# A change to a kernel

A Trainium2 kernel in Tile. Each change is traced through the code before it is run; then its result is given, and at the end why.

## The inputs

From the reference program:

~~~python
kernel_name = 'mk_conv_preact_d2_conv_nchw512_53fb84'
~~~

The reference program's inputs, by name, type and shape:

~~~text
x: float32 [8, 512, 64, 64]
L0_conv_w_q: float32 [512, 512]
L0_conv_w_off1: float32 [64]
L0_conv_b_off1: float32 [64]
L0_conv_w_off2: float32 [2, 64]
L0_conv_w_kv: float32 [1024, 512]
L0_conv_w_out: float32 [512, 512]
L0_conv_b_out: float32 [512]
L1_conv_conv_w: float32 [32, 512]
L1_conv_conv_b: float32 [32]
L1_conv_dw_w: float32 [32, 1, 3, 3]
L1_conv_dw_b: float32 [32]
L1_conv_fc1_w: float32 [256, 1024]
L1_conv_fc1_b: float32 [256]
L1_conv_fc2_w: float32 [1024, 256]
L1_conv_fc2_b: float32 [1024]
L1_conv_de_w: float32 [32, 1, 3, 3]
L1_conv_de_b: float32 [32]
L1_conv_out_w: float32 [512, 32]
L1_conv_out_b: float32 [512]
~~~

## The kernel

This version passes the check below. Parts that the changes do not touch are left out, as marked.

~~~python
from contextlib import ExitStack
import concourse.bass as bass
import concourse.tile as tile
from concourse import mybir
from concourse._compat import with_exitstack
from concourse.masks import make_identity
F32 = mybir.dt.float32
I32 = mybir.dt.int32
AF = mybir.ActivationFunctionType
ALU = mybir.AluOpType
AX = mybir.AxisListType
PSUM = bass.MemoryType.PSUM
DRAM = bass.MemoryType.DRAM
P = 128
B = 8
C = 512
NCC = C // P
HW = 64
N = HW * HW
TP = 512
NT = N // TP
NQ = TP // P
HEADS = 8
DH = 64
NK = 256
SCALE = 0.125
OFF_SCALE = 4.0
CB = 32
ROWS = 16
NB = NK + 32
EPS = 1e-5
V_WOFF1, V_BOFF1, V_BOUT, V_CONVB = 0, 1, 2, 6
V_DWW, V_DWB, V_DEW, V_DEB, V_OUTB, V_FC1B, V_OFF2 = 7, 16, 17, 26, 27, 31, 33
V_N = 37
K_GRP, K_BASE, K_GRPNO = 0, 128, 160
K_N = 176
LOGIT_MAX = 60.0
# ... lines 38 to 53 left out
):
# ... lines 55 to 57 left out
    cpool = ctx.enter_context(tc.tile_pool(name="cpool", bufs=1))
    t2 = ctx.enter_context(tc.tile_pool(name="t2", bufs=2))
    gp = ctx.enter_context(tc.tile_pool(name="gp", bufs=2))
    small = ctx.enter_context(tc.tile_pool(name="small", bufs=1))
    ps_s = ctx.enter_context(tc.tile_pool(name="ps_s", bufs=2, space=PSUM))
    ps_a = ctx.enter_context(tc.tile_pool(name="ps_a", bufs=1, space=PSUM))
    ps_mm = ctx.enter_context(tc.tile_pool(name="ps_mm", bufs=2, space=PSUM))
    dpool = ctx.enter_context(tc.tile_pool(name="dpool", bufs=2, space=DRAM))
    regions = [cpool.tile([P, NCC, N], F32, name=f"image{j}") for j in range(2)]
    spares = [cpool.tile([P, NCC, TP], F32, name=f"spare{j}") for j in range(2)]
    wbuf = cpool.tile([P, NCC, TP], F32, name="wbuf")
    wflat = wbuf.rearrange("p a n -> p (a n)")
    wout = cpool.tile([P, NCC, C], F32, name="wout")
    kt = cpool.tile([P, NCC, NK], F32, name="kt")
    vt = cpool.tile([P, 2, C], F32, name="vt")
    convw = cpool.tile([P, NCC, CB], F32, name="convw")
    outw = cpool.tile([P, C], F32, name="outw")
    fc2b = cpool.tile([P, NB], F32, name="fc2b")
    place = {b: b for b in range(B)}
    region = {b: b % 2 for b in range(B)}
    def spot(b, k):
        j = region[b]
        k %= NT + 1
        return spares[j] if k == 0 else regions[j][:, :, (k - 1) * TP : k * TP]
    def x_tile(b, t):
        return spot(b, t + 1)
    def q_tile(b, t):
        return spot(b, t)
    def out_tile(b, t):
        return spot(b, t - 1)
    ident = cpool.tile([P, P], F32, name="ident")
    make_identity(nc, ident)
    cst = cpool.tile([P, K_N], F32, name="cst")
    nc.sync.dma_start(cst, consts)
    vec = cpool.tile([P, V_N], F32, name="vec")
    nc.sync.dma_start(vec, vecs)
    nhalf = cpool.tile([P, NCC], F32, name="nhalf")
    nc.vector.memset(nhalf, -0.5)
    sel = cpool.tile([P, 2, CB], F32, name="sel")
# ... lines 97 to 99 left out
    es4 = [cpool.tile([P, 2, TP], F32, name=f"es{i}") for i in range(4)]
    free_es = list(es4)
    fold = cpool.tile([P, CB], F32, name="fold")
# ... lines 103 to 105 left out
    bounds = cpool.tile([P, B, NCC], F32, name="bounds")
    def load_wq():
        nc.sync.dma_start(wbuf, w_qT.rearrange("(cc p) o -> p cc o", p=P))
    def load_wkv(part):
        wv = w_kvT.rearrange("(cc p) o -> p cc o", p=P)
        nc.sync.dma_start(wbuf, wv[:, :, part * C : (part + 1) * C])
    def load_weights_late():
        nc.sync.dma_start(convw, conv_wT.rearrange("(cc p) o -> p cc o", p=P))
        nc.sync.dma_start(outw, out_wT)
        nc.sync.dma_start(fc2b, fc2_bias)
    def load_wout():
        nc.sync.dma_start(wout, w_outT.rearrange("(cc p) o -> p cc o", p=P))
    def col(k, n=1):
        return vec[:, k : k + n]
    def drain(*gens):
        for gen in gens:
            for _ in gen:
                pass
    def new_stats(which, b):
        return small.tile([P, NCC, NT, 6], F32, tag=f"st{which}", name=f"st{which}_{b}")
    def group_stats(st, which, b):
        nm = f"{which}_{b}"
        mv = small.tile([P, NCC, 2], F32, tag="mv", name=f"mv{nm}")
        for cc in range(NCC):
            nc.vector.bn_aggr(mv[:, cc, :], st[:, cc].rearrange("p t s -> p (t s)"))
        mean, var = mv[:, :, 0], mv[:, :, 1]
        yield None
        gps = ps_mm.tile([P, TP], F32, tag="mm", name=f"gps{nm}")
        nc.tensor.matmul(gps[:, :NCC], cst[:, K_GRP : K_GRP + P], mean, start=True, stop=True)
        gs = small.tile([P, 2, NCC], F32, tag=f"gs{which}", name=f"gs{nm}")
        nc.vector.tensor_copy(gs[:, 0], gps[:, :NCC])
        dv = small.tile([P, NCC], F32, tag="dv", name=f"dv{nm}")
# ... lines 138 to 140 left out
        yield None
        gps2 = ps_mm.tile([P, TP], F32, tag="mm", name=f"gpsb{nm}")
        nc.tensor.matmul(gps2[:, :NCC], cst[:, K_GRP : K_GRP + P], dv, start=True, stop=True)
        ve = small.tile([P, NCC], F32, tag="ve", name=f"ve{nm}")
        nc.vector.tensor_scalar_add(ve, gps2[:, :NCC], EPS)
        nc.gpsimd.tensor_tensor(gs[:, 1], ve, nhalf, ALU.pow)
        return gs
    LATE = 0.01
    offset_in = {}
    both_pools = ((t2, "t2"), (gp, "g"))
    def load_x(b, order=range(NT), queue=nc.sync):
        for t in order:
            queue.dma_start(x_tile(b, t), xs[place[b]][:, :, t * TP : (t + 1) * TP])
    def norm_x(b, st, order=range(NT)):
        for t in order:
            for cc in range(NCC):
                nc.vector.bn_stats(st[:, cc, t, :], x_tile(b, t)[:, cc, :])
                yield None
    def quarters(a):
        h = C // 2
        return [[a[:, 2 * i : 2 * i + 2, h * j : h * (j + 1)] for j in range(2)] for i in range(2)]
    def norm_q(b, st, norms):
        gs = yield from group_stats(st, 0, b)
        shift = small.tile([P, NCC], F32, tag="shift", name=f"shift_{b}")
        def normalise(t, cc):
            xc, scale = x_tile(b, t)[:, cc, :], gs[:, 1, cc : cc + 1]
            if t < 2:
                (nc.vector, nc.gpsimd)[t].tensor_scalar(
                    xc, xc, gs[:, 0, cc : cc + 1], scale, ALU.subtract, ALU.mult
                )
            else:
                nc.scalar.activation(
                    xc, xc, AF.Identity, bias=shift[:, cc : cc + 1], scale=scale
                )
        norms[b] = normalise
# ... lines 176 to 181 left out
    def project_q(b, normalise, mq, qd, pools, sums, aside=None):
        qd_px = qd.rearrange("(g h p j) d -> h p g (j d)", g=HEADS, p=P, j=2)
        s1, s2, s4, t1, t2_, first = sums
        offset_in[b] = [first, small.tile([P, TP], F32, tag="rb", name=f"qs_{b}")]
        (w11, w21), (w12, w22) = quarters(wbuf)
        V = nc.vector
        def of_weights(n):
            if b == 1:
                return
            if n == 1:
                V.tensor_add(s1, w21, w22)
            elif n == 2:
                V.tensor_sub(s2, s1, w11)
            elif n == 3:
                V.tensor_sub(w21, w11, w21)
            else:
                V.tensor_sub(s4, w12, s2)
        def of_tile(t, n):
            (x11, x12), (x21, x22) = quarters(x_tile(b, t))
            if n == 1:
                V.tensor_sub(t1, x12, x11)
            elif n == 2:
                V.tensor_sub(t2_, x22, t1)
            elif n == 3:
                V.tensor_sub(x12, x22, x12)
            else:
                V.tensor_sub(x21, x21, t2_)
        def product(bank, w, xh):
            for o in range(2):
                for k in range(2):
                    nc.tensor.matmul(
                        bank[:, o * 2 * P : (o + 1) * 2 * P],
                        w[:, k, o * P : (o + 1) * P],
                        xh[:, k, :],
                        start=(k == 0),
                        stop=(k == 1),
                    )
            return bank.rearrange("p (o n) -> p o n", o=2)
        def largest(t, i):
            if mq is not None:
                V.tensor_reduce(
                    mq[:, t, 2 * i : 2 * i + 2],
                    q_tile(b, t)[:, 2 * i : 2 * i + 2, :],
                    axis=AX.X,
                    op=ALU.max,
                    apply_absolute_value=True,
                )
        def activate(t):
            h, i = divmod(t, 4)
            o = offset_in[b][h].rearrange("p (c i r k) -> p c i r k", c=NCC, i=4, k=16)
            nc.scalar.activation(
                o[:, :, i],
                q_tile(b, t).rearrange("p c (r a k b) -> p c r a k b", r=2, a=4, b=4)[
                    :, :, :, 0, :, 0
                ],
                AF.Gelu,
                bias=col(V_BOFF1),
                scale=col(V_WOFF1),
            )
        def one_bank(t, n):
            return ps_mm.tile([P, TP], F32, tag="mm", name=f"pq_{b}_{t}_{n}")
        def two_banks(t, n):
            two = ps_s.tile([P, 2, TP], F32, tag="s", name=f"pq_{b}_{t}_{n}")
            return two[:, 0, :], two[:, 1, :]
        def by_pixel(t, k, bank=(ps_a, "pa")):
            h, ch = divmod(k, 2)
            px = q_tile(b, t)[:, :, 2 * P * h : 2 * P * (h + 1)].rearrange(
                "p c (n j) -> p c j n", j=2
            )
            pt = bank[0].tile([P, 2, 2 * P], F32, tag=bank[1], name=f"pqt_{b}_{t}_{k}")
            for j in range(2):
                for i in range(2):
                    nc.tensor.transpose(
                        pt[:, j, i * P : (i + 1) * P], px[:, 2 * ch + i, j, :], ident
                    )
            pool, tag = pools[k % len(pools)]
            qr = pool.tile([P, C], F32, tag=tag, name=f"qr_{b}_{t}_{k}")
            qr_out = qr.rearrange("p (g j d) -> p j g d", j=2, d=DH)
            qr_in = pt.rearrange("p j (g d) -> p j g d", d=DH)
            if t == NT - 1:
                nc.vector.tensor_copy(qr_out, qr_in)
            else:
                nc.scalar.copy(qr_out, qr_in)
            nc.sync.dma_start(
                qd_px[2 * t + h, :, 4 * ch : 4 * ch + 4, :],
                qr.rearrange("p (g m) -> p g m", g=4),
            )
# ... lines 269 to 271 left out
        for t in range(NT):
            (x11, x12), (x21, x22) = quarters(x_tile(b, t))
            (q11, q12), (q21, q22) = quarters(q_tile(b, t))
            def pixels(k):
                if t:
                    by_pixel(t - 1, k)
                if t + 2 < NT:
                    normalise(t + 2, k)
# ... lines 280 to 301 left out
            V.tensor_add(q22, q12, p7)
            if aside and t in (3, 4):
                largest(2, t - 3)
            yield 2.5
            p5 = product(one_bank(t, 3), s1, t1)
            pixels(2)
            V.tensor_add(q12, q12, p5)
            if t + 1 < NT:
                of_tile(t + 1, 1)
                of_tile(t + 1, 2)
# ... lines 312 to 315 left out
            V.tensor_add(q22, q22, p5)
            if t + 1 < NT:
                of_tile(t + 1, 3)
            yield 2.5
            p3 = product(one_bank(t, 4), s4, x22)
            V.tensor_add(q12, q12, p3)
            if t == 2 and aside:
                aside()
            elif t + 1 < NT:
                largest(t, 0)
                largest(t, 1)
            yield 2
        activate(NT - 1)
        yield LATE
        for k, bank in (
            (0, (ps_a, "pa")),
            (1, (ps_mm, "mm")),
            (3, (ps_a, "pn")),
            (2, (ps_mm, "mm")),
        ):
            by_pixel(NT - 1, k, bank)
            yield 0.64
        largest(NT - 1, 0)
        largest(NT - 1, 1)
    def free_of(b):
        return spot(b, NT)
    def feats_of(b):
        return free_of(b)[:, 2:4, :].rearrange("p a (c k) -> p a c k", c=2)
    def sample(b, qd):
        free, feats = free_of(b), feats_of(b)
        po = ps_mm.tile([P, TP], F32, tag="mm", name=f"po_{b}")
        for h in range(2):
            for hp in range(NCC):
                k = h * 16 + hp * 4
                nc.tensor.matmul(
                    po[:, k : k + 4],
                    offset_in[b][h][:, hp * P : (hp + 1) * P],
                    col(V_OFF2, 4),
                    start=True,
                    stop=True,
                )
        pos = small.tile([P, 32], F32, tag="pos", name=f"pos_{b}")
# ... lines 358 to 362 left out
        nc.vector.tensor_scalar(pos, pos, 2.0 / 15.0, -1.0, ALU.mult, ALU.add)
        nc.vector.tensor_scalar(pos, pos, 1.0, float(HW), ALU.add, ALU.mult)
        nc.vector.tensor_scalar(pos, pos, -1.0, 0.5, ALU.add, ALU.mult)
        ci = small.tile([P, 32], I32, tag="ci", name=f"ci_{b}")
        nc.vector.tensor_copy(ci, pos)
        lo = small.tile([P, 32], F32, tag="lo", name=f"lo_{b}")
        wgt = small.tile([P, 2, 32], F32, tag="wgt", name=f"wgt_{b}")
        nc.vector.tensor_copy(lo, ci)
        nc.vector.tensor_tensor(wgt[:, 0, :], lo, pos, ALU.is_gt)
        nc.vector.tensor_sub(lo, lo, wgt[:, 0, :])
        nc.vector.tensor_scalar(lo, lo, 0.0, float(HW - 2), ALU.max, ALU.min)
        nc.vector.tensor_sub(wgt[:, 0, :], pos, lo)
        nc.vector.tensor_scalar_add(wgt[:, 1, :], wgt[:, 0, :], -1.0)
        nc.vector.scalar_tensor_tensor(wgt, wgt, -1.0, wgt, ALU.mult, ALU.max)
        nc.vector.tensor_scalar(wgt, wgt, -1.0, 1.0, ALU.mult, ALU.add)
        nc.vector.tensor_scalar_max(wgt, wgt, 0.0)
        lov = lo.rearrange("p (hg a) -> p hg a", a=2)
        wgtv = wgt.rearrange("p k (hg a) -> p k hg a", a=2)
        rowf = small.tile([P, 2, 16], F32, tag="rowf", name=f"rowf_{b}")
        wt = small.tile([P, 2, 16, 2], F32, tag="wt", name=f"wt_{b}")
        nc.vector.scalar_tensor_tensor(
            rowf[:, 0, :], cst[:, K_GRPNO : K_GRPNO + 16], float(N), lov[:, :, 0], ALU.mult, ALU.add
        )
        nc.vector.scalar_tensor_tensor(
            rowf[:, 0, :], lov[:, :, 1], float(HW), rowf[:, 0, :], ALU.mult, ALU.add
        )
        nc.vector.tensor_scalar_add(rowf[:, 1, :], rowf[:, 0, :], float(HW))
        for ky in range(2):
            for kx in range(2):
                nc.vector.tensor_mul(wt[:, ky, :, kx], wgtv[:, ky, :, 1], wgtv[:, kx, :, 0])
        row = small.tile([P, 2, 16], I32, tag="row", name=f"row_{b}")
        nc.vector.tensor_copy(row, rowf)
        held = []
        acc = [free[:, h, :].rearrange("p (g d) -> p g d", d=DH) for h in range(2)]
        def weigh(h, half, ky, g):
            i = h * HEADS + 4 * half
            w = wt[:, ky, i : i + 4, :].unsqueeze(3).to_broadcast([P, 4, 2, DH])
            a = acc[h][:, 4 * half : 4 * half + 4, :]
            nc.vector.tensor_mul(g, g, w)
            if ky == 0:
                nc.vector.tensor_add(a, g[:, :, 0, :], g[:, :, 1, :])
            else:
                nc.vector.tensor_add(a, a, g[:, :, 0, :])
                nc.vector.tensor_add(a, a, g[:, :, 1, :])
        def to_channels(h):
            pt = ps_mm.tile([P, TP], F32, tag="mm", name=f"pf_{b}_{h}")
            for cc in range(NCC):
                nc.tensor.transpose(
                    pt[:, cc * P : (cc + 1) * P],
                    acc[h][:, 2 * cc : 2 * cc + 2, :].rearrange("p g d -> p (g d)"),
                    ident,
                )
            nc.scalar.copy(
                feats[:, :, :, h * P : (h + 1) * P],
                pt.rearrange("p (a c k) -> p a c k", a=2, c=2),
            )
        steps = [(h, half, ky) for h in range(2) for half in range(2) for ky in range(2)]
        for slot in range(2 * len(steps) + 4):
# ... lines 421 to 425 left out
            if n < len(steps):
                h, half, ky = steps[n]
                if not odd:
                    held.append(gp.tile([P, 4, 2, DH], F32, tag="g", name=f"g_{b}_{n}"))
# ... lines 430 to 438 left out
    def project_k(b, mq, w=None):
        feats = feats_of(b)
        for oc in range(NCC):
            pk = ps_mm.tile([P, TP], F32, tag="mm", name=f"pk_{b}_{oc}")
            for cc in range(NCC):
                nc.tensor.matmul(
                    pk[:, :NK],
                    (w[cc // 2][:, cc % 2] if w else wbuf[:, cc])[:, oc * P : (oc + 1) * P],
                    feats[:, cc // 2, cc % 2, :],
                    start=(cc == 0),
                    stop=(cc == NCC - 1),
                )
            nc.scalar.mul(kt[:, oc, :], pk[:, :NK], SCALE)
        if w is None:
            load_wkv(1)
        if mq is not None:
            mk = small.tile([P, 2, NCC], F32, tag="mk", name=f"mk_{b}")
            nc.vector.tensor_reduce(
                mk[:, 0, :], kt, axis=AX.X, op=ALU.max, apply_absolute_value=True
            )
            nc.vector.tensor_reduce(
                mk[:, 1, :], mq.rearrange("p t c -> p c t"), axis=AX.X, op=ALU.max
            )
            nc.vector.tensor_mul(bounds[:, b, :], mk[:, 0, :], mk[:, 1, :])
    def project_v(b, w=None):
        feats = feats_of(b)
        for h in range(2):
            pv = ps_mm.tile([P, TP], F32, tag="mm", name=f"pv_{b}_{h}")
            for cc in range(NCC):
                nc.tensor.matmul(
                    pv,
                    feats[:, cc // 2, cc % 2, h * P : (h + 1) * P],
                    w[cc // 2][:, cc % 2] if w else wbuf[:, cc, :],
                    start=(cc == 0),
                    stop=(cc == NCC - 1),
                )
            nc.scalar.copy(vt[:, h, :], pv)
    exps, sums = {}, {}
    def logits(b, t, hp):
        qt = q_tile(b, t)
        es = exps[b, t, hp] = []
        for kc in range(2):
            ps = ps_s.tile([P, 2, TP], F32, tag="s", name=f"ps_{b}_{t}_{hp}_{kc}")
            for a in range(2):
                r = DH * a
                for k in (0, DH):
                    nc.tensor.matmul(
                        ps[k : k + DH, a, :],
                        kt[r : r + DH, hp, kc * P + k : kc * P + k + DH],
                        qt[r : r + DH, hp, :],
                        start=True,
                        stop=True,
                    )
            e = free_es.pop(0)
            nc.scalar.activation(e, ps, AF.Exp)
            es.append(e)
    def weighted_values(b, t, hp):
        es = exps.pop((b, t, hp))
        pa = ps_a.tile([P, TP], F32, tag="pa", name=f"pa_{b}_{t}_{hp}")
# ... lines 498 to 509 left out
    def add_exps(b, t, hp):
        es = sums[b, t, hp]
        nc.vector.tensor_add(es[0], es[0], es[1])
        free_es.append(es[1])
    denominators, unscaled = {}, []
    def sum_exps(b, t, hp):
        if hp == 1:
            denominators[b, t] = ps_a.tile([P, TP], F32, tag="pn", name=f"pn_{b}_{t}")
        pn = denominators[b, t]
        for i in range(2):
            e = sums.pop((b, t, hp - 1 + i))[0]
            for a in range(2):
                j = 2 * a + i
                nc.tensor.matmul(
                    pn[j * CB : (j + 1) * CB, :],
                    sel[:, hp // 2, :],
                    e[:, a, :],
                    start=(hp == 1),
                    stop=(hp == NCC - 1),
                )
            free_es.append(e)
    def invert(b, t, hp):
        if hp == NCC - 1:
            rn = small.tile([P, TP], F32, tag="rn", name=f"rn_{b}_{t}")
            nc.vector.reciprocal(rn, denominators.pop((b, t)))
            for a in range(2):
                for i in range(2):
                    to, fr = DH * a + CB * (1 - i) + 2 * i, DH * a + CB * i + 2 * i
                    nc.sync.dma_start(rn[to : to + 2, :], rn[fr : fr + 2, :])
            unscaled.extend((b, t, k, rn) for k in range(NCC))
    def scale_two():
        for _ in range(min(2, len(unscaled))):
            b, t, hp, rn = unscaled.pop(0)
            rb = small.tile([P, TP], F32, tag="rb", name=f"rb_{b}_{t}_{hp}")
            nc.vector.stream_shuffle(rb, rn, [2 * (hp % 2) + hp // 2] * 32)
            ao = q_tile(b, t)[:, hp, :]
            nc.vector.tensor_mul(ao, ao, rb)
    def load_residual(b, t, oc, n=1):
        nc.sync.dma_start(
            out_tile(b, t)[:, oc : oc + n, :],
            xs[place[b]][:, oc : oc + n, t * TP : (t + 1) * TP],
        )
    def project_out(b, t, oc, st, between=None):
        ao, xt = q_tile(b, t), out_tile(b, t)
        pp = ps_mm.tile([P, TP], F32, tag="mm", name=f"pp_{b}_{t}_{oc}")
        for hp in range(NCC):
            for r in (0, DH):
                nc.tensor.matmul(
                    pp[r : r + DH, :],
                    wout[:, hp, oc * P + r : oc * P + r + DH],
                    ao[:, hp, :],
                    start=(hp == 0),
                    stop=(hp == NCC - 1),
                )
            if between:
                between(hp)
        nc.vector.scalar_tensor_tensor(
            xt[:, oc, :], pp, col(V_BOUT + oc), xt[:, oc, :], ALU.add, ALU.add
        )
        nc.vector.bn_stats(st[:, oc, t, :], xt[:, oc, :])
    def store(b, t):
        nc.sync.dma_start(outs[place[b]][:, :, t * TP : (t + 1) * TP], out_tile(b, t))
    def attention_max(b, t):
        qt = q_tile(b, t)
        for hp in range(NCC):
            pa = ps_a.tile([P, TP], F32, tag="pa", name=f"pa_{b}_{t}_{hp}")
            for a in range(2):
                hd, r = 2 * hp + a, DH * a
                nm = f"{b}_{t}_{hd}"
                ps = ps_s.tile([P, NQ, NK], F32, tag="s", name=f"ps_{nm}")
# ... lines 580 to 587 left out
                sm = small.tile([P, 2, NQ], F32, tag="sm", name=f"sm_{nm}")
# ... lines 589 to 600 left out
                for kc in range(2):
                    pt = ps_mm.tile([P, TP], F32, tag="mm", name=f"pe_{nm}_{kc}")
# ... lines 603 to 606 left out
                    et = t2.tile([P, TP], F32, tag="t2", name=f"et_{nm}_{kc}")
# ... lines 608 to 616 left out
    def convolve(b, py, cw, h, cc):
        for rb in range(4):
            nc.tensor.matmul(
                py[rb * CB : (rb + 1) * CB, :],
                cw[:, cc, :],
                out_tile(b, 2 * rb + h)[:, cc, :],
                start=(cc == 0),
                stop=(cc == NCC - 1),
            )
    def convolve_mean(pb, cw, gs, cc):
        for rb in range(4):
            nc.tensor.matmul(
                pb[rb * CB : (rb + 1) * CB, :],
                cw[:, cc, :],
                gs[:, 0, cc : cc + 1],
                start=(cc == 0),
                stop=(cc == NCC - 1),
            )
    def last_tile(b, st):
        t, nm = NT - 1, f"last_{b}"
        mv = small.tile([P, NCC, 2], F32, tag="mv", name=f"mv_{nm}")
        gs = small.tile([P, 2, NCC], F32, tag="gs1", name=f"gs_{nm}")
        dv = small.tile([P, NCC], F32, tag="dv", name=f"dv_{nm}")
        ve = small.tile([P, NCC], F32, tag="ve", name=f"ve_{nm}")
        cw = small.tile([P, NCC, CB], F32, tag="cw", name=f"cw_{nm}")
        gps = [ps_a.tile([P, TP], F32, tag=tag, name=f"{tag}_{nm}") for tag in ("pa", "pn")]
        group = cst[:, K_GRP : K_GRP + P]
        def mean(cc):
            c = slice(cc, cc + 1)
            nc.vector.bn_aggr(mv[:, cc, :], st[:, cc].rearrange("p t s -> p (t s)"))
            nc.tensor.matmul(gps[0][:, c], group, mv[:, cc, 0:1], start=True, stop=True)
            nc.vector.tensor_copy(gs[:, 0, c], gps[0][:, c])
            nc.vector.tensor_sub(dv[:, c], mv[:, cc, 0:1], gs[:, 0, c])
            nc.vector.tensor_mul(dv[:, c], dv[:, c], dv[:, c])
            nc.vector.tensor_add(dv[:, c], dv[:, c], mv[:, cc, 1:2])
        def scale(cc):
            c = slice(cc, cc + 1)
            nc.tensor.matmul(gps[1][:, c], group, dv[:, c], start=True, stop=True)
            nc.vector.tensor_scalar_add(ve[:, c], gps[1][:, c], EPS)
            nc.gpsimd.tensor_tensor(gs[:, 1, c], ve[:, c], nhalf[:, c], ALU.pow)
            nc.vector.tensor_scalar(cw[:, cc, :], convw[:, cc, :], gs[:, 1, c], None, ALU.mult)
        def between(oc):
            def step(hp):
                if hp == 0 and oc >= 2:
                    scale(oc - 2)
                elif hp == 2 and oc >= 1:
                    mean(oc - 1)
            return step
        for oc in range(NCC):
            project_out(b, t, oc, st, between(oc))
        py = ps_s.tile([P, 2, TP], F32, tag="s", name=f"py_{nm}")
        pb = ps_s.tile([P, 2, TP], F32, tag="s", name=f"pb_{nm}")[:, 0, 0:1]
        convolve(b, py[:, 0, :], cw, 0, 0)
        scale(2)
        convolve(b, py[:, 1, :], cw, 1, 0)
        convolve(b, py[:, 0, :], cw, 0, 1)
        mean(3)
        convolve(b, py[:, 1, :], cw, 1, 1)
        scale(3)
        for cc in range(NCC - 1):
            convolve_mean(pb, cw, gs, cc)
        for h in range(2):
            convolve(b, py[:, h, :], cw, h, 2)
        convolve_mean(pb, cw, gs, 3)
        for h in range(2):
            convolve(b, py[:, h, :], cw, h, 3)
        return (py[:, 0, :], py[:, 1, :]), pb
    def layer1(b, st, project, place, v, conv=None):
        w2 = {}
        for half in range(2):
            for oc, (pool, tag) in enumerate(both_pools):
                w2[half, oc] = pool.tile([P, 2 * NK], F32, tag=tag, name=f"w2_{b}_{half}_{oc}")
                nc.sync.dma_start(
                    w2[half, oc],
                    fc2_wT[oc * P : (oc + 1) * P, half * 2 * NK : (half + 1) * 2 * NK],
                )
        y = wflat[:, : (ROWS + 1) * (HW + 1)].rearrange("p (r c) -> p r c", c=HW + 1)
        yb = small.tile([P, 1], F32, tag="yb", name=f"yb_{b}")
        if conv:
            nc.vector.memset(y[:, :, 0:1], 0.0)
            nc.vector.memset(y[0:CB, 0:1, :], 0.0)
            py, pb = conv()
            nc.vector.tensor_sub(yb, col(V_CONVB), pb)
            for h in range(2):
                to, fr = y[:, 1 + 8 * h : 9 + 8 * h, 1:], py[h].rearrange("p (r c) -> p r c", c=HW)
                if h:
                    nc.vector.tensor_scalar_add(to, fr, yb)
                else:
                    nc.scalar.activation(to, fr, AF.Identity, bias=yb)
        else:
            gs = yield from group_stats(st, 1, b)
            cw = small.tile([P, NCC, CB], F32, tag="cw", name=f"cw_{b}")
            nc.vector.tensor_mul(cw, convw, gs[:, 1].unsqueeze(2).to_broadcast([P, NCC, CB]))
            yield None
            py = [ps_mm.tile([P, TP], F32, tag="mm", name=f"py_{b}_{h}") for h in range(2)]
# ... lines 712 to 714 left out
            nc.vector.memset(y[:, :, 0:1], 0.0)
            nc.vector.memset(y[0:CB, 0:1, :], 0.0)
            for h in range(2):
                nc.scalar.copy(
                    y[:, 1 + 8 * h : 9 + 8 * h, 1:], py[h].rearrange("p (r c) -> p r c", c=HW)
                )
            pb = ps_mm.tile([P, TP], F32, tag="mm", name=f"pb_{b}")
            for cc in range(NCC):
                convolve_mean(pb[:, 0:1], cw, gs, cc)
            nc.vector.tensor_sub(yb, col(V_CONVB), pb[:, 0:1])
            nc.vector.tensor_scalar_add(y[:, 1:, 1:], y[:, 1:, 1:], yb)
        for rb in range(1, 4):
            nc.vector.tensor_copy(
                y[rb * CB : (rb + 1) * CB, 0, 1:], y[(rb - 1) * CB : rb * CB, ROWS, 1:]
            )
        w1 = place.rearrange("p r (h o) -> p (r h) o", h=2)
        nc.sync.dma_start(w1, fc1_wT.rearrange("(k p) o -> p k o", p=P))
        yield None
        o = (ROWS + 1) * (HW + 1)
        z = wflat[:, o : o + NK]
        z3 = z.rearrange("p (i j) -> p i j", j=32)
        for k in range(9):
            ki, kj = divmod(k, 3)
            yk = y[:, ki : ki + 15 : 2, kj : kj + 63 : 2]
            w = col(V_DWW + k)
            if k == 0:
                nc.vector.tensor_scalar(z3, yk, w, col(V_DWB), ALU.mult, ALU.add)
            else:
                nc.vector.scalar_tensor_tensor(z3, yk, w, z3, ALU.mult, ALU.add)
        yield None
        yield None
        pz = ps_mm.tile([P, TP], F32, tag="mm", name=f"pz_{b}")
        for h in range(2):
            nc.tensor.transpose(pz[:, h * P : (h + 1) * P], z[:, h * P : (h + 1) * P], ident)
        o += NK
        zT = wflat[:, o : o + 2 * P].rearrange("p (h c) -> p h c", h=2)
        nc.vector.tensor_copy(zT, pz[:, : 2 * P].rearrange("p (h c) -> p h c", h=2))
        yield None
        ph = ps_mm.tile([P, TP], F32, tag="mm", name=f"ph_{b}")
        for k in range(8):
            rb, h = divmod(k, 2)
            j = k % 4
            nc.tensor.matmul(
                ph[j * CB : (j + 1) * CB, : 2 * P],
                zT[:, h, rb * CB : (rb + 1) * CB],
                w1[:, k, :],
                start=(k < 4),
# ... lines 762 to 766 left out
        pt = ps_mm.tile([P, TP], F32, tag="mm", name=f"pht_{b}")
        for oc in range(2):
            nc.tensor.matmul(
                pt[:, oc * CB : (oc + 1) * CB],
                parts4[:, oc * P : (oc + 1) * P],
                fold,
                start=True,
                stop=True,
            )
        hT = small.tile([P, 2, CB], F32, tag="hT", name=f"hT_{b}")
        for oc in range(2):
# ... lines 778 to 781 left out
        pu = ps_mm.tile([P, TP], F32, tag="mm", name=f"pu_{b}")
        for n0, n, rbs in ((0, NK, 4), (NK, 32, 3)):
            for oc in range(2):
                for rb in range(rbs):
                    half, c0 = divmod(rb * NK + n0, 2 * NK)
                    nc.tensor.matmul(
                        pu[rb * CB : (rb + 1) * CB, n0 : n0 + n],
                        hT[:, oc, :],
                        w2[half, oc][:, c0 : c0 + n],
# ... lines 791 to 795 left out
        nc.vector.memset(u[:, :, 32:33], 0.0)
        nc.vector.memset(u[3 * CB :, 8:9, :], 0.0)
        for r, n in ((slice(0, 3 * CB), 9), (slice(3 * CB, P), 8)):
            nc.vector.tensor_tensor(
                u[r, :n, 0:32],
# ... lines 801 to 804 left out
        def upsample(h, a):
            for c in range(2):
                vk = v[:, h, :].rearrange("p (r c) -> p r c", c=HW)[:, a::2, c::2]
                taps = [
                    (3 * wr + wc, dr, dc)
                    for wr, dr in (((2, 0), (0, 1)) if a else ((1, 0),))
                    for wc, dc in (((2, 0), (0, 1)) if c else ((1, 0),))
                ]
                for n, (k, dr, dc) in enumerate(taps):
                    uk = u[:, 4 * h + dr : 4 * h + dr + 4, dc : dc + 32]
                    w = col(V_DEW + k)
                    if n == 0:
                        nc.vector.tensor_scalar(vk, uk, w, col(V_DEB), ALU.mult, ALU.add)
                    else:
                        nc.vector.scalar_tensor_tensor(vk, uk, w, vk, ALU.mult, ALU.add)
        for h, a in ((0, 0), (0, 1), (1, 0)):
            upsample(h, a)
            yield None
        yield from project(b, v, [lambda: upsample(1, 1)])
    def out_product(po, v, h, oc, rb):
        nc.tensor.matmul(
            po,
            outw[rb * CB : (rb + 1) * CB, oc * P : (oc + 1) * P],
            v[rb * CB : (rb + 1) * CB, h, :],
            start=True,
            stop=True,
        )
    def project_beside(b, v, todo):
        room = spot(b, 0)
        turn = 0
        def buffer(k):
            nonlocal turn
            i, turn = turn, (turn + 1) % 7
            if i < 2:
                return room[:, 2 + i, :]
            if i == 4:
                return room[:, 0, :] if k >= NCC else wflat[:, NCC * TP - TP :]
            pool, tag = ((t2, "t2"), (gp, "g"))[i % 2]
            return pool.tile([P, TP], F32, tag=tag, name=f"part_{b}_{k}_{i}")
        for k in range(2 * NCC):
            h, oc = divmod(k, NCC)
            while phase[0] == 0:
                if todo:
                    todo.pop()()
                yield None
            po = []
            for i in range(2):
                po.append(ps_s.tile([P, 2, TP], F32, tag="s", name=f"po1_{b}_{k}_{i}"))
                for j in range(2):
                    out_product(po[i][:, j, :], v, h, oc, 2 * i + j)
            blocks = outs[place[b]][:, oc, :].rearrange("p (r h n) -> p h r n", r=4, h=2)[:, h]
            parts = []
            for i in range(2):
# ... lines 858 to 869 left out
            for block, part in parts:
                nc.gpsimd.dma_start(block, part, accum_op=ALU.add)
            if k + 1 < 2 * NCC:
                yield None
    def project_last(other):
        places = iter((k, cc) for k in range(1, NT) for cc in range(NCC))
        def banks(name):
            for i in range(2):
                ps = ps_s.tile([P, 2, TP], F32, tag="s", name=f"{name}_s{i}")
                for a in range(2):
                    yield ps[:, a, :]
            for i in range(2):
                yield ps_mm.tile([P, TP], F32, tag="mm", name=f"{name}_{i}")
        def project(b, v, rest):
            rest.pop()()
            todo = [(h, oc, rb) for h in range(2) for oc in range(NCC) for rb in range(4)]
            while todo:
                done = []
                for po in banks(f"po1_{b}_{len(todo)}"):
                    if todo:
                        h, oc, rb = todo.pop(0)
                        out_product(po, v, h, oc, rb)
                        done.append((2 * rb + h, oc, po))
                for t, oc, po in done:
                    xt = out_tile(b, t)[:, oc, :]
                    if t in (4, 5):
                        k, cc = next(places)
                        part = spot(other, k)[:, cc, :]
                        nc.scalar.activation(part, po, AF.Identity, bias=col(V_OUTB + oc))
                        nc.gpsimd.tensor_add(xt, xt, part)
                    else:
                        nc.vector.scalar_tensor_tensor(
                            xt, po, col(V_OUTB + oc), xt, ALU.add, ALU.add
                        )
                    nc.sync.dma_start(outs[place[b]][:, oc, t * TP : (t + 1) * TP], xt)
                yield None
        return project
    def layer1_last(b, st, other, conv=None):
        return layer1(b, st, project_last(other), spot(other, 0), wbuf[:, 0:2, :], conv)
    ROUNDS = NT * NCC
    phase = [1]
    LAG = NCC + 2
    names = [(b, t, hp) for b in range(B) for t in range(NT) for hp in range(NCC)]
    st1s, mqs = {}, {}
    def next_image(b):
        n = b + 1
        if b:
            free = spot(b - 1, 0)
            first = layer1(b - 1, st1s.pop(b - 1), project_beside, free, free[:, 0:2, :])
            other, blocks = iter(()), ()
            if n < B:
                st = new_stats(0, n)
                blocks = norm_x(n, st)
                other = norm_q(n, st, norms)
            first_load = 5
            ahead = 4
            slot = 0
            while first:
                if blocks is None and ahead:
                    next(other)
                    ahead -= 1
                if next(first, "end") == "end":
                    first = None
                if n < B:
                    if first_load <= slot < first_load + NT:
                        load_x(n, (slot - first_load,), nc.gpsimd)
                    if slot == first_load + 2 * NT:
                        load_wq()
                    if phase[0] and (slot == first_load + 3 or slot > first_load + 6):
                        for _ in range(4 if slot == first_load + 3 else 5):
                            if blocks and next(blocks, "end") == "end":
                                blocks = None
                slot += 1
                yield None
            if n < B:
                drain(other)
                while n not in samples:
                    yield None
        if n < B:
            yield from samples[n]
    qds = {}
    norms = {}
    Q_ROUND = 20
    samples = {}
    def make_q(n, sums, aside=None):
        qds[n] = dpool.tile([N * HEADS, DH], F32, tag="qd", name=f"qd_{n}")
        mqs[n] = small.tile([P, NT, NCC], F32, tag=f"mq{n % 2}", name=f"mq_{n}")
        pools = both_pools if n > 1 else both_pools[:1]
        samples[n] = sample(n, qds[n])
        yield from project_q(n, norms[n], mqs[n], qds[n], pools, sums, aside)
        if n:
            load_wkv(0)
    def room_for_sums(tiles):
        places = [tiles[i // 2][:, i % 2, :] for i in range(6)]
        return [p.rearrange("p (k o) -> p k o", k=2) for p in places[:5]] + places[5:]
    with tc.manual_schedule():
        load_x(0)
        load_wq()
        load_x(1)
        wkv = [es4[0:2], es4[2:4]]
        for i in range(2):
            for j in range(2):
                w = w_kvT.rearrange("(cc p) o -> p cc o", p=P)
                nc.sync.dma_start(wkv[i][j], w[:, 2 * j : 2 * j + 2, i * C : (i + 1) * C])
        load_weights_late()
        st = new_stats(0, 0)
        drain(norm_x(0, st))
        shared = [wout[:, i, :].rearrange("p (k o) -> p k o", k=2) for i in range(3)]
        shared += [kt[:, 0:2, :], kt[:, 2:4, :], wout[:, 3, :]]
        drain(norm_q(0, st, norms))
        st = new_stats(0, 1)
        blocks, other = norm_x(1, st), norm_q(1, st, norms)
        for n, step in enumerate(make_q(0, shared)):
            if n >= 3 * NCC and next(blocks, "end") == "end" and n >= 10 * NCC:
                next(other, None)
        drain(other)
        other = make_q(1, shared)
        room = 0
        for step in samples[0]:
            room += 6
            while room > 0:
                room -= next(other, 6) or 6
        drain(other)
        next(samples[1])
        load_wout()
        project_k(0, mqs.pop(0), wkv[0])
        logits(*names[0])
        project_v(0, wkv[1])
        for g in range(len(names)):
            b, r = divmod(g, ROUNDS)
            if r == 0 and b < B:
                beside = next_image(b)
                st1s[b] = new_stats(1, b)
            def fill(room):
                while room > 0:
                    done = next(beside, None)
                    if done is None:
                        break
                    room -= done
            summed = g % 2 == 0 and g > 0
            if g % 2 == 0:
                scale_two()
# ... lines 1012 to 1014 left out
            add_exps(*names[g])
            if r == Q_ROUND and 0 < b < B - 1:
                tiles = [free_es.pop(0) for _ in range(3)]
                made = make_q(b + 1, room_for_sums(tiles), lambda: invert(*names[g - 1]))
                while next(made) != LATE:
                    pass
                free_es.extend(tiles)
                logits(*names[g + 1])
                drain(made)
            else:
                if summed:
                    invert(*names[g - 1])
                if g + 1 < len(names):
                    logits(*names[g + 1])
            if g % 2:
                scale_two()
            phase[0] = 0
            if r >= LAG:
                fill(200)
# ... lines 1034 to 1036 left out
            k = g + 1 - LAG
            if k >= 0 and k % NCC < 2:
                load_residual(*names[k + k % NCC], 2)
            if k >= NCC and k % NCC == 2 and names[k - NCC][0] < B - 1:
                store(*names[k - NCC][:2])
            phase[0] = 1
            if r >= LAG - 1:
                fill(200)
            if b + 1 < B:
                if r == ROUNDS - 2:
                    drain(beside)
                    project_k(b + 1, mqs.pop(b + 1))
                if r == ROUNDS - 1:
                    project_v(b + 1)
        b, t, st = B - 1, NT - 1, st1s.pop(B - 1)
        sum_exps(*names[-1])
        rn = small.tile([P, TP], F32, tag="rn", name="rn_last")
        nc.vector.reciprocal(rn, denominators.pop((b, t)))
        project_out(b, t - 1, 2, st)
        for i in range(2):
            rb = ps_s.tile([P, 2, TP], F32, tag="s", name=f"rb_last_{i}")
            for j in range(2):
                hp = 2 * i + j
                for a in range(2):
                    row = CB * (2 * a + j) + i
                    nc.tensor.matmul(
                        rb[a * DH : (a + 1) * DH, j, :],
                        ident[:, row : row + 1].to_broadcast([P, DH]),
                        rn,
                        start=True,
                        stop=True,
                    )
                ao = q_tile(b, t)[:, hp, :]
                nc.vector.tensor_mul(ao, ao, rb[:, j, :])
        project_out(b, t - 1, 3, st)
        for oc in (0, 2):
            load_residual(b, t, oc, 2)
        drain(layer1_last(b, st, b - 1, lambda: last_tile(b, st)))
    halves = wflat[:, :P]
    nc.vector.memset(halves, 0.0)
    for r in (0, DH):
        nc.vector.memset(halves[r : r + DH, r : r + DH], 1.0)
    pf = ps_mm.tile([P, TP], F32, tag="mm", name="pf_bound")
    nc.tensor.matmul(
        pf[:, : B * NCC], halves, bounds.rearrange("p b c -> p (b c)"), start=True, stop=True
    )
    fl = small.tile([P, 2], F32, tag="fl", name="fl")
    nc.vector.tensor_reduce(fl[:, 0:1], pf[:, : B * NCC], axis=AX.X, op=ALU.max)
    nc.vector.tensor_scalar(fl[:, 1:2], fl[:, 0:1], LOGIT_MAX, None, ALU.is_gt)
    pc = ps_mm.tile([P, TP], F32, tag="mm", name="pf_count")
    ones = wflat[:, P : 2 * P]
    nc.vector.memset(ones, 1.0)
    nc.tensor.matmul(pc[:, 0:1], ones, fl[:, 1:2], start=True, stop=True)
    count = small.tile([P, 1], I32, tag="count", name="count")
    nc.vector.tensor_copy(count, pc[:, 0:1])
    large = nc.values_load(count[0:1, 0:1], min_val=0, max_val=P)
    with tc.If(large > 0):
        with tc.For_i(0, B, 1) as i:
            b = "m"
            place[b], region[b] = i, 0
            qd = dpool.tile([N * HEADS, DH], F32, tag="qd", name=f"qd_{b}")
            load_wq()
            load_x(b)
            st0, st1 = new_stats(0, b), new_stats(1, b)
            drain(norm_x(b, st0), norm_q(b, st0, norms))
            drain(project_q(b, norms[b], None, qd, both_pools, room_for_sums(es4)), sample(b, qd))
            load_wkv(0)
            project_k(b, None)
            project_v(b)
            for t in range(NT):
                attention_max(b, t)
                for oc in range(NCC):
                    load_residual(b, t, oc)
                    project_out(b, t, oc, st1)
            drain(layer1_last(b, st1, 1))
def kernel(**inputs):
    import numpy as np
# ... lines 1114 to 1117 left out
    def quad(a):
        return np.tile(a, (P // a.shape[0], 1))
    def cols(a):
        return a.reshape(-1, P).T
# ... lines 1122 to 1153 left out
    consts[:, K_GRPNO : K_GRPNO + 16] = np.tile(np.arange(HEADS), 2)
# ... lines 1155 to 1169 left out
    args = [
        nc.dram_tensor(k, v.shape, mybir.dt.from_np(v.dtype), kind="ExternalInput").ap()
        for k, v in arrays.items()
    ]
    args.append(nc.dram_tensor("out_dram", (B, C, N), F32, kind="ExternalOutput").ap())
# ... lines 1175 to 1179 left out
~~~

## The check

Each version is built for the chip and then run in the instruction-level simulator with its race detector on. The run must end, and the outputs must be finite and agree with the reference within bounds. A version can fail by a data race, a semaphore race, a deadlock, NaN or inf, wrong values, a read of memory that it has not written, or a refusal by the build. The simulator fills memory that was never written with NaN and refuses most reads of bytes that still belong to an earlier tile. Tile gives a tile its slot at its first write; tiles of one tag take their slots in the order in which the code first writes them, while other ready work may be reordered; a deadlock over slots is found when the kernel is built.

## Change 1, to the kernel above

~~~diff
--- before.py
+++ after.py
@@ -147,6 +147,7 @@
         return gs
     LATE = 0.01
     offset_in = {}
+    rest = {}
     both_pools = ((t2, "t2"), (gp, "g"))
     def load_x(b, order=range(NT), queue=nc.sync):
         for t in order:
@@ -335,8 +336,7 @@
         ):
             by_pixel(NT - 1, k, bank)
             yield 0.64
-        largest(NT - 1, 0)
-        largest(NT - 1, 1)
+        rest[b] = lambda: (largest(NT - 1, 0), largest(NT - 1, 1))
     def free_of(b):
         return spot(b, NT)
     def feats_of(b):
@@ -370,12 +370,14 @@
         nc.vector.tensor_copy(lo, ci)
         nc.vector.tensor_tensor(wgt[:, 0, :], lo, pos, ALU.is_gt)
         nc.vector.tensor_sub(lo, lo, wgt[:, 0, :])
+        yield 0
         nc.vector.tensor_scalar(lo, lo, 0.0, float(HW - 2), ALU.max, ALU.min)
         nc.vector.tensor_sub(wgt[:, 0, :], pos, lo)
         nc.vector.tensor_scalar_add(wgt[:, 1, :], wgt[:, 0, :], -1.0)
         nc.vector.scalar_tensor_tensor(wgt, wgt, -1.0, wgt, ALU.mult, ALU.max)
         nc.vector.tensor_scalar(wgt, wgt, -1.0, 1.0, ALU.mult, ALU.add)
         nc.vector.tensor_scalar_max(wgt, wgt, 0.0)
+        yield 0
         lov = lo.rearrange("p (hg a) -> p hg a", a=2)
         wgtv = wgt.rearrange("p k (hg a) -> p k hg a", a=2)
         rowf = small.tile([P, 2, 16], F32, tag="rowf", name=f"rowf_{b}")
@@ -657,9 +659,9 @@
             nc.vector.tensor_scalar(cw[:, cc, :], convw[:, cc, :], gs[:, 1, c], None, ALU.mult)
         def between(oc):
             def step(hp):
-                if hp == 0 and oc >= 2:
+                if hp == 2 and oc >= 2:
                     scale(oc - 2)
-                elif hp == 2 and oc >= 1:
+                if hp == 2 and oc >= 1:
                     mean(oc - 1)
             return step
         for oc in range(NCC):
@@ -681,7 +683,7 @@
         for h in range(2):
             convolve(b, py[:, h, :], cw, h, 3)
         return (py[:, 0, :], py[:, 1, :]), pb
-    def layer1(b, st, project, place, v, conv=None):
+    def layer1(b, st, project, place, v, conv=None, diag=None):
         w2 = {}
         for half in range(2):
             for oc, (pool, tag) in enumerate(both_pools):
@@ -733,11 +735,16 @@
         o = (ROWS + 1) * (HW + 1)
         z = wflat[:, o : o + NK]
         z3 = z.rearrange("p (i j) -> p i j", j=32)
+        pd = ps_mm.tile([P, TP], F32, tag="mm", name=f"pd_{b}")[:, :NK] if diag else None
         for k in range(9):
             ki, kj = divmod(k, 3)
             yk = y[:, ki : ki + 15 : 2, kj : kj + 63 : 2]
             w = col(V_DWW + k)
-            if k == 0:
+            if diag:
+                nc.tensor.matmul(pd, diag[k], yk, start=(k == 0), stop=(k == 8))
+                if k == 8:
+                    nc.scalar.activation(z, pd, AF.Identity, bias=col(V_DWB))
+            elif k == 0:
                 nc.vector.tensor_scalar(z3, yk, w, col(V_DWB), ALU.mult, ALU.add)
             else:
                 nc.vector.scalar_tensor_tensor(z3, yk, w, z3, ALU.mult, ALU.add)
@@ -817,6 +824,31 @@
                         nc.vector.tensor_scalar(vk, uk, w, col(V_DEB), ALU.mult, ALU.add)
                     else:
                         nc.vector.scalar_tensor_tensor(vk, uk, w, vk, ALU.mult, ALU.add)
+        if diag:
+            for h, tag in enumerate(("pa", "pn")):
+                pv = ps_a.tile([P, TP], F32, tag=tag, name=f"pv_{b}_{h}")
+                phases = pv.rearrange("p (r c) -> p r c", c=HW)
+                for a in range(2):
+                    for c in range(2):
+                        taps = [
+                            (3 * wr + wc, dr, dc)
+                            for wr, dr in (((2, 0), (0, 1)) if a else ((1, 0),))
+                            for wc, dc in (((2, 0), (0, 1)) if c else ((1, 0),))
+                        ]
+                        for n, (k, dr, dc) in enumerate(taps):
+                            nc.tensor.matmul(
+                                phases[:, a::2, c::2],
+                                diag[9 + k],
+                                u[:, 4 * h + dr : 4 * h + dr + 4, dc : dc + 32],
+                                start=(n == 0),
+                                stop=(n == len(taps) - 1),
+                            )
+                if h:
+                    nc.vector.tensor_scalar_add(v[:, h, :], pv, col(V_DEB))
+                else:
+                    nc.scalar.activation(v[:, h, :], pv, AF.Identity, bias=col(V_DEB))
+            yield from project(b, v, [lambda: None])
+            return
         for h, a in ((0, 0), (0, 1), (1, 0)):
             upsample(h, a)
             yield None
@@ -904,8 +936,8 @@
                     nc.sync.dma_start(outs[place[b]][:, oc, t * TP : (t + 1) * TP], xt)
                 yield None
         return project
-    def layer1_last(b, st, other, conv=None):
-        return layer1(b, st, project_last(other), spot(other, 0), wbuf[:, 0:2, :], conv)
+    def layer1_last(b, st, other, conv=None, diag=None):
+        return layer1(b, st, project_last(other), spot(other, 0), wbuf[:, 0:2, :], conv, diag)
     ROUNDS = NT * NCC
     phase = [1]
     LAG = NCC + 2
@@ -954,7 +986,7 @@
     def make_q(n, sums, aside=None):
         qds[n] = dpool.tile([N * HEADS, DH], F32, tag="qd", name=f"qd_{n}")
         mqs[n] = small.tile([P, NT, NCC], F32, tag=f"mq{n % 2}", name=f"mq_{n}")
-        pools = both_pools if n > 1 else both_pools[:1]
+        pools = both_pools if n != 1 else both_pools[:1]
         samples[n] = sample(n, qds[n])
         yield from project_q(n, norms[n], mqs[n], qds[n], pools, sums, aside)
         if n:
@@ -984,12 +1016,15 @@
                 next(other, None)
         drain(other)
         other = make_q(1, shared)
+        next(other)
+        rest.pop(0)()
         room = 0
         for step in samples[0]:
-            room += 6
+            room += 6 if step is None else 2
             while room > 0:
                 room -= next(other, 6) or 6
         drain(other)
+        rest.pop(1)()
         next(samples[1])
         load_wout()
         project_k(0, mqs.pop(0), wkv[0])
@@ -1021,6 +1056,7 @@
                 free_es.extend(tiles)
                 logits(*names[g + 1])
                 drain(made)
+                rest.pop(b + 1)()
             else:
                 if summed:
                     invert(*names[g - 1])
@@ -1049,29 +1085,36 @@
                 if r == ROUNDS - 1:
                     project_v(b + 1)
         b, t, st = B - 1, NT - 1, st1s.pop(B - 1)
+        deal = es4[3][:, 1, :P]
+        nc.gpsimd.memset(deal, 0.0)
+        for q in range(4):
+            nc.gpsimd.tensor_copy(
+                deal[:, CB * q : CB * q + 4].rearrange("p (i k) -> p i k", i=2),
+                ident[:, DH * (q // 2) : DH * (q // 2 + 1)].rearrange("p (i r) -> p i r", i=2)[
+                    :, :, 0:2
+                ],
+            )
         sum_exps(*names[-1])
         rn = small.tile([P, TP], F32, tag="rn", name="rn_last")
         nc.vector.reciprocal(rn, denominators.pop((b, t)))
+        diag = []
+        for k in range(18):
+            d = es4[k // 8][:, k // 4 % 2, k % 4 * P : (k % 4 + 1) * P]
+            w = col((V_DWW if k < 9 else V_DEW - 9) + k)
+            nc.scalar.activation(d, ident, AF.Copy, scale=w)
+            diag.append(d)
         project_out(b, t - 1, 2, st)
-        for i in range(2):
-            rb = ps_s.tile([P, 2, TP], F32, tag="s", name=f"rb_last_{i}")
-            for j in range(2):
-                hp = 2 * i + j
-                for a in range(2):
-                    row = CB * (2 * a + j) + i
-                    nc.tensor.matmul(
-                        rb[a * DH : (a + 1) * DH, j, :],
-                        ident[:, row : row + 1].to_broadcast([P, DH]),
-                        rn,
-                        start=True,
-                        stop=True,
-                    )
-                ao = q_tile(b, t)[:, hp, :]
-                nc.vector.tensor_mul(ao, ao, rb[:, j, :])
+        rows = ps_s.tile([P, 2, TP], F32, tag="s", name="rn_rows")[:, 0, :]
+        nc.tensor.matmul(rows, deal, rn, start=True, stop=True)
         project_out(b, t - 1, 3, st)
+        for hp in range(NCC):
+            rb = small.tile([P, TP], F32, tag="rb", name=f"rb_last_{hp}")
+            nc.vector.stream_shuffle(rb, rows, [2 * (hp % 2) + hp // 2] * 32)
+            ao = q_tile(b, t)[:, hp, :]
+            nc.vector.tensor_mul(ao, ao, rb)
         for oc in (0, 2):
             load_residual(b, t, oc, 2)
-        drain(layer1_last(b, st, b - 1, lambda: last_tile(b, st)))
+        drain(layer1_last(b, st, b - 1, lambda: last_tile(b, st), diag))
     halves = wflat[:, :P]
     nc.vector.memset(halves, 0.0)
     for r in (0, DH):
~~~

### Trace

1. Hunks in order.
   - `rest = {}`, and `project_q` ends with `rest[b] = lambda: ...` in place of two `largest` calls. It touches `mq` and the q tile.
   - `sample` gains two `yield 0`.
   - `last_tile.between`: `scale(oc - 2)` moves to `hp == 2`, ahead of `mean(oc - 1)`. It touches `ps_a` "pa" and "pn".
   - `layer1` takes `diag`. A "mm" bank `pd` accumulates nine matmuls, and "pa"/"pn" banks `pv` hold the upsampling.
   - `layer1_last` forwards `diag`. `pools` becomes both pools for n = 0.
   - The prologue adds `next(other)`, `rest.pop(0)()`, `rest.pop(1)()` and a room rule. The loop adds `rest.pop(b + 1)()`.
   - The tail adds `deal` in `es4[3][:, 1, :P]`, `diag` in `es4[0..2]`, one `deal` matmul into an "s" slot, and shuffles into "rb".

2. `rest`: is each key set before its pop? `rest[0]` is set when `make_q(0, shared)` is run to its end by `enumerate`. `rest[1]` is set within the `for step in samples[0]` loop, ahead of `drain(other)`, and `rest[b + 1]` in `drain(made)` for b = 1..6. The late read uses `q_tile(b, 7)` = `spot(b, 7)`, while `sample` writes `free_of(b)` = `spot(b, 8)`, another 512 columns of the region. For image 0, `project_k(0, mqs.pop(0), ...)` follows the pop. The loop's `project_k(b + 1, ...)` at r = 30 follows r = 20. `largest` closes over its own `b` and `mq`, and the "m" entry is never called. These orders hold.

3. `yield 0`: can a consumer mistake it? In `fill`, `done is None` is false for 0 and the loop goes on. In the prologue 0 is not None, so room grows by 2. `while next(made) != LATE` never sees samples. Only pacing changes.

4. `between`: for oc = 2, hp = 2: `scale(0)` then `mean(1)`. `mean(0)` ran at oc = 1, so `dv[:, 0]` is written. For oc = 3: `scale(1)`, `mean(2)`. Then `scale(2)`, `mean(3)` and `scale(3)` as before. `convolve(..., 0, 0)` needs `cw[:, 0]`, written at oc = 2. Sources precede uses.

5. `diag` in `layer1`: `pd` starts at k = 0 and stops at k = 8, 256 fp32 in one bank, with ACT reading after k = 8. In `pv` each of four phases finishes its taps before the next phase's start. The start clears the bank's written bits and not its data, as the Trainium skill says of PSUM, so completed phases keep their values. With h = 0 and 1 in separate banks, eight phases of 4 x 32 = 128 columns fill 1024 values. Only `pv` and `col(V_DEB)` are read, so nothing unwritten is taken.

6. `diag` placement: k = 0..7 lie in `es4[0]`, 8..15 in `es4[1]`, 16 and 17 in `es4[2][:, 0, 0:256]`. All are written after `sum_exps(*names[-1])`. `deal` is different: its memset and four copies come before that call. Question: which `es4` tiles still hold exponentials at that point?

7. Run `free_es` by hand. It begins [0,1,2,3]; `logits(0)` takes 0,1.
   - g=0: `add_exps` frees es[1] = 1, giving [2,3,1], held 0. `logits(1)` takes 2,3.
   - g=1: frees 3, giving [1,3], held 0,2. `logits(2)` takes 1,3, leaving nothing.
   - g=2: `logits(3)` needs two tiles and `add_exps` supplies one, so `sum_exps(*names[1])` must sit in the omitted lines ahead of it. It frees 0,2; `add_exps` frees 3: [0,2,3], held 1. `logits(3)` takes 0,2.
   - g=3: frees 2: [3,2], held 1,0. `logits(4)` takes 3,2.
   - g=4: frees 1,0 then 2: [1,0,2], held 3. `logits(5)` takes 1,0.
   - g=5: frees 0: [2,0], held 3,1. `logits(6)` takes 2,0.
   - g=6: frees 3,1 then 0: [3,1,0], held 2. `logits(7)` takes 3,1.
   - g=7: frees 1: [0,1], held 2,3. `logits(8)` takes 0,1.
   - g=8: frees 2,3 then 1: [2,3,1], held 0, the g=0 state. The period is 8.

8. Does round r = 20 disturb this? g mod 8 is 4 there; the three free tiles [1,0,2] are all popped and `free_es.extend(tiles)` restores the same order before `logits`. There are 8 x 8 x 4 = 256 names, so the last g = 255 is 7 mod 8. After its `add_exps`, `es4[2]` holds names[254] and `es4[3]` holds names[255]. The omitted part of `weighted_values` is taken to store `es` in `sums` in its own order, as `add_exps` uses it.

9. So the first tail lines hit live data. `nc.gpsimd.memset(deal, 0.0)` overwrites `es4[3][:, 1, 0:128]`, and the copies put identity entries in 16 of those columns. Tile follows program order: the writes come after `add_exps(255)` and before the matmul of `sum_exps`. The waits therefore make the damage certain and leave no race. In `sum_exps`, hp = 3, i = 1, a = 1 gives j = 3 and reads `e[:, 1, :]`, including the zeroed columns.

10. What does it produce? Rows 96..127 of `pn` sum hp = 1 and hp = 3 through `sel[:, 0, :]` and `sel[:, 1, :]`. The lines filling `sel` are omitted, but the old tail read row `CB * (2 * a + j) + i` with i = hp // 2, so row 97 is the denominator of hp = 3 alone. Its 112 untouched-by-copy columns are sums of 128 zeros over each partition, hence 0. `nc.vector.reciprocal(rn, ...)` then gives inf there. The `deal` matmul multiplies that inf by zero weights, so NaN spreads over all rows of those columns in `rows`, then through the shuffles to `ao` and `project_out`.

11. Remaining places. `stream_shuffle` reads one PSUM input on VectorE, which may read PSUM. Rows per quadrant q are columns 32q..32q+3 of `deal`, identity columns 64(q//2) + {0,1,32,33}, matching the index `2 * (hp % 2) + hp // 2`. GpSimd touches only SBUF for `deal`. The extra "g" slots for image 0 rotate with bufs 2 and each `qr` is consumed by its store.

12. Weighing: the one fault found is `deal` placed in `es4[3]` while it still carries the last head pair's exponentials. It is met on every schedule, and zero denominators turn it into non-finite numbers before any comparison of values. The forecast is a failure by inf, then NaN, in the last tile of image 7. The residual doubt lies in the omitted lines of `weighted_values` and `sel`.

Verdict before the run: it produces NaN or inf (chance of passing: 7 in 100).

### Result

The version produced NaN or inf.

~~~text
NonfiniteError: rn_last_19273 has 1792 nonfinite elements, 2.734375%
~~~

## Trying a fix

Steps 9 and 10 found it: `deal` overwrites `es4[3]` before `sum_exps(*names[-1])` reads it. The message's 1792 elements of `rn_last` are 16 rows, likely the alternate rows of `sel`'s quadrant, times the 112 columns that the copies leave zero. The memset belongs after that read.

~~~diff
--- before.py
+++ after.py
@@ -1086,4 +1086,5 @@
                     project_v(b + 1)
         b, t, st = B - 1, NT - 1, st1s.pop(B - 1)
+        sum_exps(*names[-1])
         deal = es4[3][:, 1, :P]
         nc.gpsimd.memset(deal, 0.0)
@@ -1095,5 +1096,4 @@
                 ],
             )
-        sum_exps(*names[-1])
         rn = small.tile([P, TP], F32, tag="rn", name="rn_last")
         nc.vector.reciprocal(rn, denominators.pop((b, t)))
~~~

The last matmuls of `sum_exps` now precede the memset in program order, so Tile makes the GpSimd writes wait for them, and the denominators come from whole exponentials. `deal` is still complete before the `rows` matmul. No tile or slot is added. The remaining risk is a fault that the early stop hid: the shuffle from PSUM, the `diag` matmuls or values in the last image. Their indices and spans recount correctly, so a pass is likely. Chance of passing: 88 in 100.

The patched version passed the check.

The run confirms the cure: the denominators are summed from whole exponentials, and the tail's shuffles and `diag` products agree with the reference within bounds. The hunks were not tested one by one, and the patched version was not run on a chip. Given up is the early building of `deal`, whose GpSimd writes now wait for the last `sum_exps`. By step 7's list, `es4[0]` was free and could hold it early, with the `diag` blocks moved on by one.

## Why change 1 failed

Program order fixes which value a read takes. Tile keeps a write that the code places before a read ahead of it, and does not ask whether the older data is still wanted. The code gives the lifetime: `sum_exps` is the last reader of a held tile, and its `free_es.append(e)` marks the end. Before the change the tail wrote nothing into `es4` and took its weights from `ident`. A chip would be harmed too, since the ordered writes destroy live data there as well (not run).

The trace in hindsight. The forecast was right. Step 9 decided it, resting on the hand run of `free_es` in steps 7 and 8; a recount gives the same lists, the same period and the same last holder. Steps 7, 8 and 10 rested on left-out lines: the place of the looped `sum_exps` call, the order stored in `sums`, and the contents of `sel`. The message's count is what step 10's 112 zero columns give in 16 rows of denominators, and the pass after the move settles that a live half was overwritten; neither separates names[255] from names[254]. The NaN spread in step 10 lies after the stop, so it was not seen. The patched version's pass bears out the cause and is in keeping with steps 5 and 11, whose `diag` matmuls and shuffle from PSUM the early stop had left untested.

To carry over. When a change borrows a buffer from a hand-kept free list for new constants, run the list to the last trip and check that the borrowed tile's last reader comes before the first new write in program order; Tile orders the accesses but does not know that the data is still wanted.
